# A change to a kernel

A Trainium2 kernel in Tile for eight cores. Each change is traced through the code before it is run; then its result is given, and at the end why.

## The inputs

From the reference program:

~~~python
kernel_name = 'mk_sandwich_d1_jaxref_r4_a0256f'
_drawn_inputs = setup_float32
def setup_float32(seed: int=0):
    np.random.seed(seed)
    _w = jnp.asarray
    def _L0_attn_setup():
        import jax, jax.numpy as jnp
        import numpy as np
        B, T, HID = (16, 128, 256)
        NH, NKV, D = (8, 4, 128)
        THETA = 10000.0
        def _rotate_half(x):
            x1, x2 = (x[..., :x.shape[-1] // 2], x[..., x.shape[-1] // 2:])
            return jnp.concatenate((-x2, x1), axis=-1)
        key = jax.random.key(0)
        k0, k1, k2, k3, k4 = jax.random.split(key, 5)
        s = 0.02
        return {'hidden_states': jax.random.normal(k0, (B, T, HID), dtype=jnp.float32), 'Wq': s * jax.random.normal(k1, (HID, NH * D), dtype=jnp.float32), 'Wk': s * jax.random.normal(k2, (HID, NKV * D), dtype=jnp.float32), 'Wv': s * jax.random.normal(k3, (HID, NKV * D), dtype=jnp.float32), 'Wo': s * jax.random.normal(k4, (NH * D, HID), dtype=jnp.float32)}
    _L0_attn_in = _L0_attn_setup()
    def _L0_ffn_setup():
        import jax, jax.numpy as jnp
        import numpy as np
        N_EXPERTS = 8
        TOP_K = 2
        D_MODEL = 256
        HIDDEN = 1024
        ROUTED_H = 256
        BATCH, SEQ = (2, 1024)
        key = jax.random.key(0)
        ks = jax.random.split(key, 8)
        std = 0.02
        return {'x': jax.random.normal(ks[0], (BATCH, SEQ, D_MODEL), dtype=jnp.float32), 'w12': std * jax.random.normal(ks[1], (N_EXPERTS, 2 * ROUTED_H, D_MODEL), dtype=jnp.float32), 'w3': std * jax.random.normal(ks[2], (N_EXPERTS, D_MODEL, ROUTED_H), dtype=jnp.float32), 'shared_w1': std * jax.random.normal(ks[3], (HIDDEN, D_MODEL), dtype=jnp.float32), 'shared_w2': std * jax.random.normal(ks[4], (HIDDEN, D_MODEL), dtype=jnp.float32), 'shared_w3': std * jax.random.normal(ks[5], (D_MODEL, HIDDEN), dtype=jnp.float32), 'router_w': std * jax.random.normal(ks[6], (N_EXPERTS, D_MODEL), dtype=jnp.float32), 'expert_bias': jnp.zeros((N_EXPERTS,), dtype=jnp.float32)}
    _L0_ffn_in = _L0_ffn_setup()
    _d = {'L0_attn_hidden_states': _L0_attn_in['hidden_states'], 'L0_attn_Wq': _L0_attn_in['Wq'], 'L0_attn_Wk': _L0_attn_in['Wk'], 'L0_attn_Wv': _L0_attn_in['Wv'], 'L0_attn_Wo': _L0_attn_in['Wo'], 'L0_ffn_w12': _L0_ffn_in['w12'], 'L0_ffn_w3': _L0_ffn_in['w3'], 'L0_ffn_shared_w1': _L0_ffn_in['shared_w1'], 'L0_ffn_shared_w2': _L0_ffn_in['shared_w2'], 'L0_ffn_shared_w3': _L0_ffn_in['shared_w3'], 'L0_ffn_router_w': _L0_ffn_in['router_w'], 'L0_ffn_expert_bias': _L0_ffn_in['expert_bias']}
    _x0 = _d['L0_attn_hidden_states']
    _d['L0_attn_hidden_states'] = jax.random.normal(jax.random.fold_in(jax.random.key(0), 1), (16, 512, 256), dtype=_x0.dtype)
    del _x0
    return _d
def setup_float32(seed=0):
    import zlib
    import numpy as np
    out = dict(_drawn_inputs(seed))
    spreads = {'L0_ffn_expert_bias': (0.0, 0.1)}
    factors = {}
    for name, (base, spread) in spreads.items():
        noise = np.random.default_rng([zlib.crc32(name.encode()), seed]).standard_normal(out[name].shape)
        drawn = base * np.exp(spread * noise) if base else spread * noise
        out[name] = jnp.asarray(drawn.astype(out[name].dtype))
    for name, factor in factors.items():
        out[name] = (out[name] * factor).astype(out[name].dtype)
    return out
def setup_inputs():
    return {k: jnp.asarray(v).astype(jnp.bfloat16) for k, v in setup_float32(0).items()}
~~~

## The kernel

This version passes the check below. Parts that the changes do not touch are left out, as marked.

~~~python
from contextlib import ExitStack
import numpy as np
import ml_dtypes
import concourse.bass as bass
from concourse import mybir
from concourse.libnrt import PhysicalAddress, logical_to_physical_core_id
from concourse.replica_groups import get_dma_mask_from_physical
BF = mybir.dt.bfloat16
F = mybir.dt.float32
I32 = mybir.dt.int32
U32 = mybir.dt.uint32
ALU = mybir.AluOpType
ACT = mybir.ActivationFunctionType
ET = mybir.EngineType
AX = mybir.AxisListType
EPS = 1e-5
NH, NKV, T, HID, E = 8, 4, 512, 256, 8
SCALE = 1.0 / float(np.sqrt(128.0))
# ... lines 19 to 24 left out
def rope_tables():
    d = np.arange(64, dtype=np.float64) * 2.0 / 128.0
    inv = 1.0 / 10000.0**d
    ang = np.outer(inv, np.arange(T, dtype=np.float64))
# ... lines 29 to 35 left out
def kernel(tc, ins, outs):
# ... lines 37 to 44 left out
    rx = nc.dram_tensor("rx", [7, 8, 128, 256], BF)
    es = ExitStack()
    with es:
        W = es.enter_context(tc.sbuf_pool(name="w", bufs=1))
        A = es.enter_context(tc.sbuf_pool(name="act", bufs=1))
        P = es.enter_context(tc.psum_pool(name="ps", bufs=1))
        att = ExitStack()
        Q = att.enter_context(tc.sbuf_pool(name="att", bufs=2))
        M = es.enter_context(tc.sbuf_pool(name="tmp", bufs=2, side="right"))
        def big(dt=F, n=1024):
            return P.tile([128, n], dt, name="big", tag="big", bufs=2)
        def sm(dt=F, n=512):
            return P.tile([128, n], dt, name="sm", tag="sm", bufs=4)
        es.enter_context(tc.manual_schedule(engines={ET.SP, ET.PE, ET.Pool, ET.DVE, ET.Activation}))
        xs = A.tile([128, 8, 256], BF, name="xs")
# ... lines 60 to 64 left out
        cs = W.tile([128, 2, T], BF, name="cs")
        wo = W.tile([128, 8, 256], BF, name="wo")
# ... lines 67 to 69 left out
        nc.sync.dma_start(out=xs[:, 0:2, :], in_=xv[:, 0:2, :])
        nc.scalar.dma_start(out=xs[:, 2:4, :], in_=xv[:, 2:4, :])
        nc.sync.dma_start(out=wk[:], in_=ins["L0_attn_Wk"][:, :].rearrange("(k p) n -> p k n", p=128))
        nc.scalar.dma_start(out=cst[:], in_=c_d[:, :])
        nc.sync.dma_start(out=xs[:, 4:8, :], in_=xv[:, 4:8, :])
# ... lines 75 to 79 left out
        ident, upper, ones = cst[:, 0:128], cst[:, 128:256], cst[:, 256:384]
        cosT, sinT = cs[:, 0, :], cs[:, 1, :]
        w1T = W.tile([128, 2, 1024], BF, name="w1T")
        w2T = W.tile([128, 2, 1024], BF, name="w2T")
# ... lines 84 to 86 left out
        neghalf = W.tile([128, 8], F, name="neghalf")
# ... lines 88 to 92 left out
        nc.vector.memset(neghalf[:], -0.5)
        nc.scalar.activation(out=warm[:], in_=epst[:, 0:1], func=ACT.Sqrt)
        pw = sm()
        for _ in range(18):
            nc.tensor.matmul(pw[:, 0:256], lhsT=zero[:, 0:128], rhs=zero[:], start=True, stop=True)
        vsb = Q.tile([128, 8, 4, 130], BF, name="vsb", bufs=1)
        nc.gpsimd.memset(vsb[:, :, :, 128:129], 1.0)
        def load_early():
            nc.sync.dma_start(out=wo[:], in_=ins["L0_attn_Wo"][:, :].rearrange("(k p) n -> p k n", p=128))
            nc.sync.dma_start_transpose(out=w1T[:], in_=ins["L0_ffn_shared_w1"][:, :])
            nc.sync.dma_start_transpose(out=w2T[:], in_=ins["L0_ffn_shared_w2"][:, :])
        def load_late():
            nc.sync.dma_start(out=rc[:], in_=rc_d[:, :])
            nc.sync.dma_start(out=biasb[:], in_=ins["L0_ffn_expert_bias"][:].rearrange("(o e) -> o e", o=1).broadcast_to([128, 8]))
            for b in range(2):
                nc.sync.dma_start(out=XS[b][:, :].rearrange("(n p) d -> p n d", p=128), in_=zero[:, None, :].broadcast_to([128, NT, 256]))
            nc.sync.dma_start_transpose(out=w3T[:], in_=ins["L0_ffn_shared_w3"][:, :])
# ... lines 110 to 127 stand in the diff
            rs = M.tile([128, 4], F, name="rs1")
            for n in range(4):
                stats(xs[:, 4 * b + n, :], mv[:, n, :])
            nc.scalar.activation(out=rs[:], in_=mv[:, :, 1], func=ACT.Sqrt, bias=epst[:, 0:1])
            nc.vector.reciprocal(out=rs[:], in_=rs[:])
            for n in range(4):
                nc.vector.tensor_scalar(out=xh[:, n, :], in0=xs[:, 4 * b + n, :], scalar1=mv[:, n, 0:1], scalar2=rs[:, n : n + 1], op0=ALU.subtract, op1=ALU.mult)
            return xh
        def ln_turn(b, xh, hh):
            pt = sm(BF, 1024)
            for n in (2 * hh, 2 * hh + 1):
                for k in range(2):
                    o = k * 256 + (n - 2 * hh) * 128
                    nc.tensor.transpose(pt[:, o : o + 128], xh[:, n, k * 128 : (k + 1) * 128], ident)
            c0 = b * 512 + hh * 256
            nc.scalar.copy(out=xT[:, :, c0 : c0 + 256], in_=pt[:, 0:512].rearrange("p (k t) -> p k t", k=2))
        turning = []
        def turn_step():
            if turning:
                turning.pop(0)()
        def qk_chunk(b, c, pool_t2):
            p = big()
            for i in range(2):
                h = 2 * c + i
# ... lines 152 to 158 stand in the diff
            nc.sync.dma_start(out=swp[0:64], in_=raw[64:128])
            nc.sync.dma_start(out=swp[64:128], in_=raw[0:64])
# ... lines 161 to 172 stand in the diff
            def pooled():
                second()
                turning.insert(1, both)
            turning.append(pooled if pool_t2 else rest)
        def v_tile(b, n):
# ... lines 178 to 184 stand in the diff
                yield
                if ci in (1, 2):
# ... lines 187 to 193 stand in the diff
        def attn(b):
            def score(g, widths, ptiles):
                p = big()
                tot = sum(w for _, w in widths)
                pt = Q.tile([128, 2, tot], BF, name=f"pt{widths[0][0]}", bufs=3)
# ... lines 199 to 205 stand in the diff
                for j, w in widths:
                    nc.gpsimd.affine_select(out=pt[:, :, off : off + 128], in_=pt[:, :, off : off + 128], pattern=[[0, 2], [1, 128]], compare_op=ALU.is_ge, fill=0.0, base=0, channel_multiplier=-1)
                    ptiles.append((pt, off))
                    off += w
            def weighted(g, i, ptiles):
                po = sm()
                for h in range(2):
# ... lines 213 to 223 stand in the diff
                yield
            for g in range(4):
                cur = []
                for w, rows in zip(PARTS, ((0, 1), (2,), (3,))):
                    if g < 3:
                        score(g + 1, w, cur)
                    for i in rows:
                        weighted(g, i, prev)
                    yield
                prev = cur
        def range_flag():
            ok = A.tile([128, 64], F, name="ok")
            okb = A.tile([128, 64], BF, name="okb")
            flat = rl[:].rearrange("p b n -> p (b n)")
            nc.vector.tensor_scalar(out=ok[:], in0=flat, scalar1=1e-20, scalar2=None, op0=ALU.is_ge)
            nc.vector.scalar_tensor_tensor(out=okb[:], in0=flat, scalar=1e30, in1=ok[:], op0=ALU.is_le, op1=ALU.mult)
            yield
            pf = sm()
            nc.tensor.matmul(pf[0:1, 0:64], lhsT=ones[:, 0:1], rhs=okb[:], start=True, stop=True)
            cnt = A.tile([1, 1], F, name="okc")
            nc.vector.tensor_reduce(out=cnt[:], in_=pf[0:1, 0:64], axis=AX.X, op=ALU.add)
            bad = flag["bad"] = A.tile([1, 1], I32, name="bad")
# ... lines 246 to 281 stand in the diff
            oTs, pas, rsa = {}, {}, {}
# ... lines 283 to 291 stand in the diff
                pa = pas[i] = sm()
                for h in range(8):
                    nc.tensor.matmul(pa[:, 0:256], lhsT=oTs[i][:, h, :], rhs=wo[:, h, :], start=(h == 0), stop=(h == 7))
                stats(pa[:, 0:256], mva[:, i, :])
                rsa[i] = rstd_of(mva[:, i, 1:2], 1, f"a{n}")
            def residual(i):
                n = 4 * b + i
                nc.vector.scalar_tensor_tensor(out=x1[:, n, :], in0=pas[i][:, 0:256], scalar=rsa[i][:], in1=xs[:, n, :], op0=ALU.mult, op1=ALU.add)
                stats(x1[:, n, :], mvb[:, i, :])
                rsb[i] = rstd_of(mvb[:, i, 1:2], 1, f"b{n}")
                nc.vector.scalar_tensor_tensor(out=nca[:, n : n + 1], in0=mva[:, i, 0:1], scalar=-1.0, in1=rsa[i][:], op0=ALU.mult, op1=ALU.mult)
            def normal(i):
                n = 4 * b + i
                nc.vector.tensor_scalar(out=xh2[:, n, :], in0=x1[:, n, :], scalar1=mvb[:, i, 0:1], scalar2=rsb[i][:], op0=ALU.subtract, op1=ALU.mult)
            def flip(i):
                n = 4 * b + i
                pt = sm(BF, 1024)
                for k in range(2):
                    nc.tensor.transpose(pt[:, k * 128 : (k + 1) * 128], xh2[:, n, k * 128 : (k + 1) * 128], ident)
                nc.scalar.copy(out=x2T[:, :, n * 128 : (n + 1) * 128], in_=pt[:, 0:256].rearrange("p (k t) -> p k t", k=2))
            fs = {"T": turn, "A": project, "B": residual, "C": normal, "F": flip}
            for slot in "T0 T1 A0 T2 A1 B0 T3 A2 B1 C0 A3 B2 C1 F0 B3 C2 F1 C3 F2 F3".split():
                fs[slot[0]](int(slot[1]))
                yield slot
        gate = A.tile([128, 8, 2], F, name="gate")
        idx = A.tile([128, 8, 2], I32, name="idx")
        eis = {}
        keep = {}
        def kept(name, b, shape, dt):
            if (name, b) not in keep:
                keep[name, b] = A.tile(shape, dt, name=f"{name}{b}")
            return keep[name, b]
        def route(b):
            pr = sm()
            for i in range(4):
                for k in range(2):
                    nc.tensor.matmul(pr[:, i * 8 : (i + 1) * 8], lhsT=x2T[:, k, (4 * b + i) * 128 : (4 * b + i + 1) * 128], rhs=rT[:, k, 0:8], start=(k == 0), stop=(k == 1))
            sc = kept("sc", b, [128, 4, 8], F)
            nc.scalar.activation(out=sc[:], in_=pr[:, 0:32].rearrange("p (i e) -> p i e", i=4), func=ACT.Tanh, scale=0.5)
            yield
            nc.vector.tensor_scalar(out=sc[:], in0=sc[:], scalar1=0.5, scalar2=0.5, op0=ALU.mult, op1=ALU.add)
            sel = M.tile([128, 4, 8], F, name="sel")
            nc.vector.tensor_tensor(out=sel[:], in0=sc[:], in1=biasb[:, None, :].broadcast_to([128, 4, 8]), op=ALU.add)
            m8 = M.tile([128, 4, 8], F, name="m8")
            mi = M.tile([128, 4, 8], U32, name="mi")
# ... lines 337 to 341 left out
            mf = M.tile([128, 4, 2], F, name="mf")
            nc.vector.tensor_copy(out=mf[:], in_=mi[:, :, 0:2])
            oh = kept("oh", b, [128, 4, 2, 8], F)
            nc.vector.tensor_tensor(out=oh[:], in0=mf[:, :, :, None].broadcast_to([128, 4, 2, 8]), in1=rc[:, None, None, 0:8].broadcast_to([128, 4, 2, 8]), op=ALU.is_equal)
            ohs = kept("ohs", b, [128, 4, 8], BF)
            nc.vector.tensor_tensor(out=ohs[:], in0=oh[:, :, 0, :], in1=oh[:, :, 1, :], op=ALU.add)
            yield
            pc = sm()
# ... lines 350 to 355 left out
            gt = M.tile([128, 8, 4], F, name="gt")
            nc.vector.tensor_tensor(out=gt[:], in0=pc[:, 32:40, None].broadcast_to([128, 8, 4]), in1=rc[:, None, 8:12].broadcast_to([128, 8, 4]), op=ALU.is_gt)
            nt = M.tile([128, 8], F, name="nt")
            nc.vector.tensor_reduce(out=nt[:], in_=gt[:], axis=AX.X, op=ALU.add)
            yield
            cm = M.tile([128, 8, 8], F, name="cm")
            nc.vector.tensor_tensor(out=cm[:], in0=nt[:, None, :].broadcast_to([128, 8, 8]), in1=rc[:, 12:76].rearrange("p (a b) -> p a b", a=8), op=ALU.mult)
            first = M.tile([128, 8], F, name="first")
            nc.vector.tensor_reduce(out=first[:], in_=cm[:], axis=AX.X, op=ALU.add)
            pm = M.tile([128, 4, 8], F, name="pm")
            nc.vector.scalar_tensor_tensor(out=pm[:], in0=first[:, None, :].broadcast_to([128, 4, 8]), scalar=128.0, in1=pc[:, 0:32].rearrange("p (i e) -> p i e", i=4), op0=ALU.mult, op1=ALU.add)
            yield
            pp = M.tile([128, 4, 2, 8], F, name="pp")
            nc.vector.tensor_tensor(out=pp[:], in0=oh[:], in1=pm[:, :, None, :].broadcast_to([128, 4, 2, 8]), op=ALU.mult)
            pf = M.tile([128, 4, 2], F, name="pf")
            nc.vector.tensor_reduce(out=pf[:], in_=pp[:], axis=AX.X, op=ALU.add)
            nc.vector.tensor_copy(out=idx[:, 4 * b : 4 * b + 4, :], in_=pf[:])
            yield
            last = M.tile([1, 8], F, name="last")
            nc.vector.tensor_tensor(out=last[:], in0=first[0:1, :], in1=nt[0:1, :], op=ALU.add)
            le = M.tile([1, 15, 8], F, name="le")
            nc.vector.tensor_tensor(out=le[:], in0=rc[0:1, 76:91, None].broadcast_to([1, 15, 8]), in1=last[:, None, :].broadcast_to([1, 15, 8]), op=ALU.is_ge)
            ef = M.tile([1, 16], F, name="ef")
            nc.vector.tensor_reduce(out=ef[:, 0:15], in_=le[:], axis=AX.X, op=ALU.add)
            ei = A.tile([1, 16], I32, name=f"ei{b}")
# ... lines 381 to 383 left out
            tg = M.tile([128, 4, 2, 8], F, name="tg")
            nc.vector.tensor_tensor(out=tg[:], in0=oh[:], in1=sc[:, :, None, :].broadcast_to([128, 4, 2, 8]), op=ALU.mult)
            nc.vector.tensor_reduce(out=gate[:, 4 * b : 4 * b + 4, :], in_=tg[:], axis=AX.X, op=ALU.add)
            yield
            sc_ins = []
            for i in range(4):
                for k in range(2):
                    n = 4 * b + i
                    d = nc.gpsimd.indirect_dma_start(out=XS[b][:, :], out_offset=bass.IndirectOffsetOnAxis(ap=idx[:, n, k : k + 1], axis=0), in_=xh2[:, n, :], in_offset=None)
# ... lines 393 to 397 left out
        hs_of = {}
        def shared_h(b):
            ts = slice(b * 512, (b + 1) * 512)
            hs = hs_of[b] = kept("hs", b, [128, 8, 512], BF)
            for j in range(8):
                p = big()
                for half in range(2):
                    for k in range(2):
                        wsrc = (w1T if half == 0 else w2T)[:, k, j * 128 : (j + 1) * 128]
                        nc.tensor.matmul(p[:, half * 512 : (half + 1) * 512], lhsT=wsrc, rhs=x2T[:, k, ts], start=(k == 0), stop=(k == 1))
                s = M.tile([128, 512], BF, name="silu", bufs=3)
                nc.scalar.activation(out=s[:], in_=p[:, 0:512], func=ACT.Silu)
                nc.vector.tensor_tensor(out=hs[:, j, :], in0=s[:], in1=p[:, 512:1024], op=ALU.mult)
                yield
        def shared_y(b, i, stop):
            py = sm()
            for j in range(8):
                nc.tensor.matmul(py[:, 0:256], lhsT=hs_of[b][:, j, i * 128 : (i + 1) * 128], rhs=w3T[:, j, :], start=(j == 0), stop=stop and j == 7)
            return py
        def sparse_load(b):
            xg = C.tile([128, 2, NT * 128], BF, name=f"xg{b}", bufs=1)
# ... lines 419 to 421 left out
        def sparse(b, xg):
            ev = {}
            def load_ids(u):
                if u < len(pairs):
                    t0, w = pairs[u]
                    _, vals = nc.values_load_multi_w_load_instructions(eis[b][0:1, t0 : t0 + w], engines=[ET.PE], min_val=0, max_val=7, skip_runtime_bounds_check_because="a count of experts clamped to 7")
# ... lines 428 to 430 left out
            def up(u):
                t0, w = pairs[u]
                p = big()
                for q in range(w):
                    t = t0 + q
                    for k in range(2):
                        nc.tensor.matmul(p[:, q * 512 : (q + 1) * 512], lhsT=xg[:, k, t * 128 : (t + 1) * 128], rhs=weT[:, bass.ds(ev[t], 1), k * 512 : (k + 1) * 512].rearrange("p o m -> p (o m)"), start=(k == 0), stop=(k == 1))
                pv = p[:].rearrange("p (q m) -> p q m", q=2)
                s = M.tile([128, 2, 256], BF, name="silu", bufs=3)
                nc.scalar.activation(out=s[:, 0:w, :], in_=pv[:, 0:w, 0:256], func=ACT.Silu)
                hps[u] = C.tile([128, 2, 256], BF, name="hp", bufs=3)
                nc.vector.tensor_tensor(out=hps[u][:, 0:w, :], in0=s[:, 0:w, :], in1=pv[:, 0:w, 256:512], op=ALU.mult)
            def flip(u):
                w = pairs[u][1]
                pt = sm(BF, 1024)
                for q in range(w):
                    for k in range(2):
                        nc.tensor.transpose(pt[:, (2 * q + k) * 128 : (2 * q + k + 1) * 128], hps[u][:, q, k * 128 : (k + 1) * 128], ident)
                hTs[u] = C.tile([128, 4, 128], BF, name="hT", bufs=3)
                nc.vector.tensor_copy(out=hTs[u][:, 0 : 2 * w, :], in_=pt[:, 0 : 256 * w].rearrange("p (a t) -> p a t", t=128))
            def down(u):
                t0, w = pairs[u]
                py = sm()
                for q in range(w):
                    for k in range(2):
                        nc.tensor.matmul(py[:, q * 256 : (q + 1) * 256], lhsT=hTs[u][:, 2 * q + k, :], rhs=weT[:, bass.ds(ev[t0 + q], 1), 1024 + k * 256 : 1024 + (k + 1) * 256].rearrange("p o m -> p (o m)"), start=(k == 0), stop=(k == 1))
                ys = C.tile([128, 2, 256], BF, name="ys", bufs=3)
                nc.scalar.copy(out=ys[:, 0:w, :], in_=py[:, 0 : 256 * w].rearrange("p (q d) -> p q d", d=256))
# ... lines 459 to 471 left out
        def gather(b, i):
            yg = C.tile([128, 2, 256], BF, name="yg", bufs=4)
            for k in range(2):
                n = 4 * b + i
                nc.gpsimd.indirect_dma_start(out=yg[:, k, :], out_offset=None, in_=YS[b][:, :], in_offset=bass.IndirectOffsetOnAxis(ap=idx[:, n, k : k + 1], axis=0))
            return yg
        mvy = A.tile([128, 8, 2], F, name="mvy")
        rsy = {}
        def gate_diag(n):
            dg = C.tile([128, 2, 128], BF, name="dg", bufs=4)
            for k in range(2):
                nc.vector.tensor_scalar(out=dg[:, k, :], in0=ident, scalar1=gate[:, n, k : k + 1], scalar2=None, op0=ALU.mult)
            return dg
        def add_routed(n, py, dg, yg, tail, held=None):
            if held is not None:
                nc.tensor.matmul(py[:, 0:256], lhsT=ident, rhs=held, start=True, stop=False)
            for k in range(2):
                nc.tensor.matmul(py[:, 0:256], lhsT=dg[:, k, :], rhs=yg[:, k, :], start=False, stop=(k == 1))
            stats(py[:, 0:256], mvy[:, n, :])
            if tail:
                rsy[n] = A.tile([128, 1], F, name=f"rsy{n}")
                nc.scalar.activation(out=rsy[n][:], in_=mvy[:, n, 1:2], func=ACT.Sqrt, bias=epst[:, 0:1])
                nc.vector.reciprocal(out=rsy[n][:], in_=rsy[n][:])
            else:
                rsy[n] = rstd_of(mvy[:, n, 1:2], 1, f"y{n}")
        def finish(n, py):
            acc = C.tile([128, 256], F, name="acc")
            cb = M.tile([128, 1], F, name="cb")
            nc.vector.scalar_tensor_tensor(out=acc[:], in0=py[:, 0:256], scalar=rsy[n][:], in1=x1[:, n, :], op0=ALU.mult, op1=ALU.add)
            nc.vector.scalar_tensor_tensor(out=cb[:], in0=mvy[:, n, 0:1], scalar=rsy[n][:], in1=nca[:, n : n + 1], op0=ALU.mult, op1=ALU.subtract, reverse1=True)
            nc.scalar.activation(out=osend[:, n, :], in_=acc[:], func=ACT.Identity, bias=cb[:])
        def step(gen, count=1):
            for _ in range(count):
                next(gen, None)
        def drain(gen):
            for _ in gen:
                pass
# ... lines 509 to 519 stand in the diff
        ln_turn(1, xh_1, 1)
        step(q0, 2)
        for _ in range(4):
            turn_step()
            step(q0)
        for _ in range(10):
            turn_step()
            step(q1)
        load_early()
        a0 = attn(0)
        for t in range(15):
            turn_step()
            step(a0)
        while turning:
            turn_step()
        load_late()
        prt = sm(BF, 1024)
        for k in range(2):
            nc.tensor.transpose(prt[:, k * 16 : k * 16 + 8], rw[:, k * 128 : (k + 1) * 128], ident[0:8, 0:8])
        nc.vector.tensor_copy(out=rT[:, :, 0:8], in_=prt[:, 0:32].rearrange("p (k e) -> p k e", k=2)[:, :, 0:8])
        a1, p0, r0 = attn(1), post(0), route(0)
# ... lines 541 to 567 stand in the diff
            py = shared_y(0, y0[0], True)
            nc.scalar.copy(out=ysh[:, y0[0], :], in_=py[:, 0:256])
            y0[0] += 1
        for what in plan.split():
            if what == "y":
                held_y()
            else:
                step({"p": p1, "r": r0, "s": r0, "t": r1, "h": h0}[what])
        drain(h0)
        drain(p1)
        drain(r0)
# ... lines 579 to 619 stand in the diff
                                osend[:, a:z, :],
                                remote_sem=cc.sems[pi],
                                pid=dst.pnc,
# ... lines 623 to 638 stand in the diff
                pys[i] = shared_y(1, i, False)
                add_routed(4 + i, pys[i], dgs[i], yg1[i], True)
                if i:
                    finish(3 + i, pys[i - 1])
                if i == 2:
# ... lines 644 to 647 stand in the diff
~~~

## The check

Each version is built for the chip and then run in the instruction-level simulator with its race detector on. The run must end, and the outputs must be finite and agree with the reference within bounds. A version can fail by a data race, a semaphore race, a deadlock, NaN or inf, wrong values, a read of memory that it has not written, or a refusal by the build. The simulator fills memory that was never written with NaN and refuses most reads of bytes that still belong to an earlier tile. Tile gives a tile its slot at its first write; tiles of one tag take their slots in the order in which the code first writes them, while other ready work may be reordered; a deadlock over slots is found when the kernel is built.

## Change 1, to the kernel above

~~~diff
--- before.py
+++ after.py
@@ -110,18 +110,20 @@
             for e in range(8):
                 nc.sync.dma_start_transpose(out=weT[:, e, 0:1024].rearrange("p (k h) -> p k h", k=2), in_=ins["L0_ffn_w12"][e, :, :])
                 nc.sync.dma_start_transpose(out=weT[:, e, 1024:1536].rearrange("p (k h) -> p k h", k=2), in_=ins["L0_ffn_w3"][e, :, :])
-        def rstd_of(var_ap, n, tag):
+        def rstd_into(r, var_ap, n):
             ve = M.tile([128, n], F, name="ve", tag=f"ve{n}", bufs=4)
             nc.gpsimd.tensor_tensor(out=ve[:], in0=var_ap, in1=epst[:, 0:n], op=ALU.add)
+            nc.gpsimd.tensor_tensor(out=r[:], in0=ve[:], in1=neghalf[:, 0:n], op=ALU.pow)
+        def rstd_of(var_ap, n, tag):
             r = A.tile([128, n], F, name="rs" + tag)
-            nc.gpsimd.tensor_tensor(out=r[:], in0=ve[:], in1=neghalf[:, 0:n], op=ALU.pow)
+            rstd_into(r, var_ap, n)
             return r
         def stats(src, mv_out):
             st = M.tile([128, 6], F, name="st", bufs=4)
             nc.vector.bn_stats(out=st[:], in_=src)
             nc.vector.bn_aggr(out=mv_out, in_=st[:])
         xT = A.tile([128, 2, 1024], BF, name="xT")
-        qk = Q.tile([128, 2, 12, T], BF, name="qk", bufs=1)
+        qk = Q.tile([128, 8, 3, T], BF, name="qk", bufs=1)
         def ln_in(b):
             mv = A.tile([128, 4, 2], F, name=f"mv1_{b}")
             xh = Q.tile([128, 4, 256], BF, name="xh")
@@ -152,7 +154,7 @@
                 for k in range(2):
                     wsrc = wq[:, k, h * 128 : (h + 1) * 128] if h < 8 else wk[:, k, (h - 8) * 128 : (h - 7) * 128]
                     nc.tensor.matmul(p[:, i * 512 : (i + 1) * 512], lhsT=wsrc, rhs=xT[:, k, b * 512 : (b + 1) * 512], start=(k == 0), stop=(k == 1))
-            sl = slice(2 * c, 2 * c + 2)
+            dst = qk[:, 4 * b + c, 0:2, :] if c < 4 else qk[:, 4 * b + 2 * c - 8 : 4 * b + 2 * c - 6, 2, :]
             raw = Q.tile([128, 2, T], BF, name="raw", bufs=3)
             swp = Q.tile([128, 2, T], BF, name="swp", bufs=7)
             nc.scalar.copy(out=raw[:], in_=p[:].rearrange("p (i t) -> p i t", i=2))
@@ -161,12 +163,12 @@
             cb = cosT[:, None, :].broadcast_to([128, 2, T])
             sb = sinT[:, None, :].broadcast_to([128, 2, T])
             t2 = Q.tile([128, 2, T], BF, name="t2", bufs=3)
-            nc.vector.tensor_tensor(out=qk[:, b, sl, :], in0=raw[:], in1=cb, op=ALU.mult)
+            nc.vector.tensor_tensor(out=dst, in0=raw[:], in1=cb, op=ALU.mult)
             def second():
                 eng = nc.gpsimd if pool_t2 else nc.vector
                 eng.tensor_tensor(out=t2[:], in0=swp[:], in1=sb, op=ALU.mult)
             def both():
-                nc.vector.tensor_tensor(out=qk[:, b, sl, :], in0=qk[:, b, sl, :], in1=t2[:], op=ALU.add)
+                nc.vector.tensor_tensor(out=dst, in0=dst, in1=t2[:], op=ALU.add)
             def rest():
                 second()
                 both()
@@ -178,7 +180,7 @@
             p = sm()
             for k in range(2):
                 nc.tensor.matmul(p[:], lhsT=xT[:, k, (4 * b + n) * 128 : (4 * b + n + 1) * 128], rhs=wv[:, k, :], start=(k == 0), stop=(k == 1))
-            nc.scalar.copy(out=vsb[:, 4 * b + n, :, 0:128], in_=p[:].rearrange("p (g d) -> p g d", g=4))
+            nc.scalar.copy(out=vsb[:, 4 * b : 4 * b + 4, n, 0:128], in_=p[:].rearrange("p (g d) -> p g d", g=4))
         def qkv(b):
             for ci, c in enumerate([4, 0, 1, 5, 2, 3]):
                 qk_chunk(b, c, ci in (1, 3, 5))
@@ -187,7 +189,7 @@
                     for n in (2 * ci - 2, 2 * ci - 1):
                         v_tile(b, n)
                         yield
-        osb = A.tile([128, 2, 4, 8, 128], BF, name="osb")
+        osb = A.tile([128, 8, 4, 2, 128], BF, name="osb")
         rl = A.tile([128, 2, 32], F, name="rl")
         rlv = rl[:].rearrange("p b (i h) -> p b i h", i=4)
         PARTS = ([(0, 512)], [(1, 384)], [(2, 256), (3, 128)])
@@ -199,7 +201,7 @@
                 for i in range(2):
                     off = 0
                     for j, w in widths:
-                        nc.tensor.matmul(p[:, i * 512 + off : i * 512 + off + w], lhsT=qk[:, b, 8 + g, j * 128 : (j + 1) * 128], rhs=qk[:, b, 2 * g + i, j * 128 : 512], start=True, stop=True)
+                        nc.tensor.matmul(p[:, i * 512 + off : i * 512 + off + w], lhsT=qk[:, 4 * b + g, 2, j * 128 : (j + 1) * 128], rhs=qk[:, 4 * b + g, i, j * 128 : 512], start=True, stop=True)
                         off += w
                 nc.scalar.activation(out=pt[:], in_=p[:].rearrange("p (i t) -> p i t", i=2)[:, :, 0:tot], func=ACT.Exp, scale=SCALE)
                 off = 0
@@ -213,11 +215,11 @@
                     for j in range(i + 1):
                         pt, off = ptiles[j]
                         s = off + (i - j) * 128
-                        nc.tensor.matmul(po[:, h * 129 : (h + 1) * 129], lhsT=pt[:, h, s : s + 128], rhs=vsb[:, 4 * b + j, g, 0:129], start=(j == 0), stop=(j == i))
+                        nc.tensor.matmul(po[:, h * 129 : (h + 1) * 129], lhsT=pt[:, h, s : s + 128], rhs=vsb[:, 4 * b + g, j, 0:129], start=(j == 0), stop=(j == i))
                 pov = po[:, 0:258].rearrange("p (h d) -> p h d", h=2)
                 r2 = rlv[:, b, i, 2 * g : 2 * g + 2]
                 nc.vector.reciprocal(out=r2, in_=pov[:, :, 128])
-                nc.vector.tensor_tensor(out=osb[:, b, i, 2 * g : 2 * g + 2, :], in0=pov[:, :, 0:128], in1=r2[:, :, None].broadcast_to([128, 2, 128]), op=ALU.mult)
+                nc.vector.tensor_tensor(out=osb[:, 4 * b + g, i, :, :], in0=pov[:, :, 0:128], in1=r2[:, :, None].broadcast_to([128, 2, 128]), op=ALU.mult)
             prev = []
             for w in PARTS:
                 score(0, w, prev)
@@ -246,36 +248,77 @@
             nc.vector.tensor_scalar(out=bad[:], in0=cnt[:], scalar1=BAD_AT, scalar2=None, op0=ALU.is_lt)
             yield
         flag = {}
-        def attn_true_max(b):
-            for h in range(8):
-                g = h // 2
-                for i in range(4):
-                    n = (i + 1) * 128
-                    p = sm()
-                    nc.tensor.matmul(p[:, 0:n], lhsT=qk[:, b, h, i * 128 : n], rhs=qk[:, b, 8 + g, 0:n], start=True, stop=True)
-                    s = Q.tile([128, 512], F, name="fs", tag="t2", bufs=3)
-                    nc.scalar.copy(out=s[:, 0:n], in_=p[:, 0:n])
-                    nc.gpsimd.affine_select(out=s[:, i * 128 : n], in_=s[:, i * 128 : n], pattern=[[-1, 128]], compare_op=ALU.is_ge, fill=-3.0e38, base=0, channel_multiplier=1)
-                    m = M.tile([128, 1], F, name="fm")
-                    nc.vector.tensor_reduce(out=m[:], in_=s[:, 0:n], axis=AX.X, op=ALU.max)
-                    nc.vector.tensor_scalar(out=s[:, 0:n], in0=s[:, 0:n], scalar1=m[:], scalar2=None, op0=ALU.subtract)
-                    pe = Q.tile([128, 1024], BF, name="fp", tag="raw", bufs=3)
-                    nc.scalar.activation(out=pe[:, 0:n], in_=s[:, 0:n], func=ACT.Exp, scale=SCALE)
-                    tp = sm(BF, 1024)
-                    for j in range(i + 1):
-                        nc.tensor.transpose(tp[:, j * 128 : (j + 1) * 128], pe[:, j * 128 : (j + 1) * 128], ident)
-                    ts = Q.tile([128, 1024], BF, name="ft", tag="raw", bufs=3)
-                    nc.vector.tensor_copy(out=ts[:, 0:n], in_=tp[:, 0:n])
-                    po = sm()
-                    for j in range(i + 1):
-                        nc.tensor.matmul(po[:, 0:129], lhsT=ts[:, j * 128 : (j + 1) * 128], rhs=vsb[:, 4 * b + j, g, 0:129], start=(j == 0), stop=(j == i))
-                    rr = M.tile([128, 1], F, name="fr")
-                    nc.vector.reciprocal(out=rr[:], in_=po[:, 128:129])
-                    nc.vector.tensor_scalar(out=osb[:, b, i, h, :], in0=po[:, 0:128], scalar1=rr[:], scalar2=None, op0=ALU.mult)
+        def one(ap):
+            return ap.rearrange("p o d -> p (o d)")
+        def attn_true_max():
+            with tc.For_i(0, 8) as bg:
+                for r in range(2):
+                    for i in range(4):
+                        n = (i + 1) * 128
+                        p = sm()
+                        nc.tensor.matmul(p[:, 0:n], lhsT=one(qk[:, bass.ds(bg, 1), r, i * 128 : n]), rhs=one(qk[:, bass.ds(bg, 1), 2, 0:n]), start=True, stop=True)
+                        s = Q.tile([128, 512], F, name="fs", tag="t2", bufs=3)
+                        nc.scalar.copy(out=s[:, 0:n], in_=p[:, 0:n])
+                        nc.gpsimd.affine_select(out=s[:, i * 128 : n], in_=s[:, i * 128 : n], pattern=[[-1, 128]], compare_op=ALU.is_ge, fill=-3.0e38, base=0, channel_multiplier=1)
+                        m = M.tile([128, 1], F, name="fm")
+                        nc.vector.tensor_reduce(out=m[:], in_=s[:, 0:n], axis=AX.X, op=ALU.max)
+                        nc.vector.tensor_scalar(out=s[:, 0:n], in0=s[:, 0:n], scalar1=m[:], scalar2=None, op0=ALU.subtract)
+                        pe = Q.tile([128, 1024], BF, name="fp", tag="raw", bufs=3)
+                        nc.scalar.activation(out=pe[:, 0:n], in_=s[:, 0:n], func=ACT.Exp, scale=SCALE)
+                        tp = sm(BF, 1024)
+                        for j in range(i + 1):
+                            nc.tensor.transpose(tp[:, j * 128 : (j + 1) * 128], pe[:, j * 128 : (j + 1) * 128], ident)
+                        ts = Q.tile([128, 1024], BF, name="ft", tag="raw", bufs=3)
+                        nc.vector.tensor_copy(out=ts[:, 0:n], in_=tp[:, 0:n])
+                        po = sm()
+                        for j in range(i + 1):
+                            nc.tensor.matmul(po[:, 0:129], lhsT=ts[:, j * 128 : (j + 1) * 128], rhs=one(vsb[:, bass.ds(bg, 1), j, 0:129]), start=(j == 0), stop=(j == i))
+                        rr = M.tile([128, 1], F, name="fr")
+                        nc.vector.reciprocal(out=rr[:], in_=po[:, 128:129])
+                        nc.vector.tensor_scalar(out=one(osb[:, bass.ds(bg, 1), i, r, :]), in0=po[:, 0:128], scalar1=rr[:], scalar2=None, op0=ALU.mult)
+        def post_again():
+            with tc.For_i(0, 4) as i:
+                pt = sm(BF, 1024)
+                for h in range(8):
+                    nc.tensor.transpose(pt[:, h * 128 : (h + 1) * 128], one(osb[:, h // 2, bass.ds(i, 1), h % 2, :]), ident)
+                oT = Q.tile([128, 8, 128], BF, name="fo", tag="t2", bufs=3)
+                nc.scalar.copy(out=oT[:], in_=pt[:].rearrange("p (h t) -> p h t", h=8))
+                pa = sm()
+                for h in range(8):
+                    nc.tensor.matmul(pa[:, 0:256], lhsT=oT[:, h, :], rhs=wo[:, h, :], start=(h == 0), stop=(h == 7))
+                ma, mb = M.tile([128, 2], F, name="fma"), M.tile([128, 2], F, name="fmb")
+                ra, rb = M.tile([128, 1], F, name="fra"), M.tile([128, 1], F, name="frb")
+                xa = M.tile([128, 256], F, name="fxa", bufs=1)
+                stats(pa[:, 0:256], ma[:])
+                rstd_into(ra, ma[:, 1:2], 1)
+                nc.vector.scalar_tensor_tensor(out=xa[:], in0=pa[:, 0:256], scalar=ra[:], in1=one(xs[:, bass.ds(i, 1), :]), op0=ALU.mult, op1=ALU.add)
+                stats(xa[:], mb[:])
+                rstd_into(rb, mb[:, 1:2], 1)
+                nc.vector.tensor_copy(out=one(x1[:, bass.ds(i, 1), :]), in_=xa[:])
+                nc.vector.scalar_tensor_tensor(out=nca[:, bass.ds(i, 1)], in0=ma[:, 0:1], scalar=-1.0, in1=ra[:], op0=ALU.mult, op1=ALU.mult)
+                xb = M.tile([128, 256], BF, name="fxb", bufs=1)
+                nc.vector.tensor_scalar(out=xb[:], in0=xa[:], scalar1=mb[:, 0:1], scalar2=rb[:], op0=ALU.subtract, op1=ALU.mult)
+                nc.vector.tensor_copy(out=one(xh2[:, bass.ds(i, 1), :]), in_=xb[:])
+                pf = sm(BF, 1024)
+                for k in range(2):
+                    nc.tensor.transpose(pf[:, k * 128 : (k + 1) * 128], xb[:, k * 128 : (k + 1) * 128], ident)
+                for k in range(2):
+                    nc.scalar.copy(out=x2T[:, k, bass.ds(i * 128, 128)], in_=pf[:, k * 128 : (k + 1) * 128])
+        def shared_h_again(b, units):
+            hs = hs_of[b]
+            with tc.For_i(0, units) as j:
+                p = big()
+                for half in range(2):
+                    for k in range(2):
+                        nc.tensor.matmul(p[:, half * 512 : (half + 1) * 512], lhsT=(w1T, w2T)[half][:, k, bass.ds(j * 128, 128)], rhs=x2T[:, k, b * 512 : (b + 1) * 512], start=(k == 0), stop=(k == 1))
+                s = M.tile([128, 512], BF, name="silu", bufs=3)
+                nc.scalar.activation(out=s[:], in_=p[:, 0:512], func=ACT.Silu)
+                nc.vector.tensor_tensor(out=one(hs[:, bass.ds(j, 1), :]), in0=s[:], in1=p[:, 512:1024], op=ALU.mult)
         x1 = A.tile([128, 8, 256], F, name="x1")
         nca = A.tile([128, 8], F, name="nca")
         xh2 = A.tile([128, 8, 256], BF, name="xh2")
         x2T = A.tile([128, 2, 1024], BF, name="x2T")
+        turns = {}
         def post(b):
             mva = A.tile([128, 4, 2], F, name=f"mva{b}")
             mvb = A.tile([128, 4, 2], F, name=f"mvb{b}")
@@ -283,9 +326,11 @@
             def turn(i):
                 pt = sm(BF, 1024)
                 for h in range(8):
-                    nc.tensor.transpose(pt[:, h * 128 : (h + 1) * 128], osb[:, b, i, h, :], ident)
-                oTs[i] = M.tile([128, 8, 128], BF, name="oT")
+                    nc.tensor.transpose(pt[:, h * 128 : (h + 1) * 128], osb[:, 4 * b + h // 2, i, h % 2, :], ident)
+                if i not in oTs:
+                    oTs[i] = M.tile([128, 8, 128], BF, name="oT")
                 nc.scalar.copy(out=oTs[i][:], in_=pt[:].rearrange("p (h t) -> p h t", h=8))
+            turns[b] = turn
             rsb = {}
             def project(i):
                 n = 4 * b + i
@@ -509,11 +554,11 @@
         def own_store(a, z):
             nc.sync.dma_start(out=out[a * 128 : z * 128, :].rearrange("(n p) d -> p n d", p=128), in_=osend[:, a:z, :])
         xh_0 = ln_in(0)
+        ln_turn(0, xh_0, 0)
+        ln_turn(0, xh_0, 1)
         xh_1 = ln_in(1)
         nc.scalar.activation(out=warm[:], in_=epst[:, 0:1], func=ACT.Exp)
         q0, q1 = qkv(0), qkv(1)
-        ln_turn(0, xh_0, 0)
-        ln_turn(0, xh_0, 1)
         step(q0, 2)
         ln_turn(1, xh_1, 0)
         step(q0, 2)
@@ -541,27 +586,29 @@
         for t in range(15):
             step(p0, 2)
             step(a1)
-            if t >= 12:
+            if t >= 13:
                 step(r0)
         drain(a1)
-        h0, f = shared_h(0), range_flag()
+        h0, f, p1 = shared_h(0), range_flag(), post(1)
         step(f)
         step(h0)
         step(f)
-        step(h0)
-        rv = nc.values_load(flag["bad"][0:1, 0:1], engines=[ET.PE, ET.Activation, ET.DVE, ET.Pool], min_val=0, max_val=1, skip_runtime_bounds_check_because="a comparison result")
+        step(p1, 2)
+        step(r0)
+        step(h0, 2)
+        rv = nc.values_load(flag["bad"][0:1, 0:1], min_val=0, max_val=1, skip_runtime_bounds_check_because="a comparison result")
         with tc.If(rv > 0):
-            attn_true_max(0)
-            attn_true_max(1)
-            drain(post(0))
-            again = shared_h(0)
-            step(again, 2)
+            attn_true_max()
+            post_again()
+            shared_h_again(0, 3)
+            turns[1](0)
+            turns[1](1)
             again = route(0)
             step(again, 3)
         att.close()
         C = es.enter_context(tc.sbuf_pool(name="moe", bufs=2))
-        p1, r1 = post(1), route(1)
-        plan = "p p h p r p p p h r p p p h r p p p h r p p p h r p p p h p p s s s s s s s s t h t y t y t y t y t"
+        r1 = route(1)
+        plan = "p p r p p h r p p p r s h p p r s p s p h s p s r p s h p s p s h p p p t h t y t y t y t y t t t"
         y0 = [0]
         ysh = C.tile([128, 4, 256], BF, name="ysh", bufs=1)
         def held_y():
@@ -579,41 +626,46 @@
         xg0 = sparse_load(0)
         s0 = sparse(0, xg0)
         step(s0)
-        step(r1, 2)
         drain(r1)
         step(s0, 3)
         xg1 = sparse_load(1)
         drain(s0)
         yg0 = [gather(0, i) for i in range(4)]
+        dg0 = [gate_diag(i) for i in range(4)]
         s1 = sparse(1, xg1)
-        drain(s1)
+        step(s1, 9)
+        pys = {}
         h1 = shared_h(1)
-        step(h1)
-        pys = {}
-        yg1 = []
-        dg0 = [gate_diag(i) for i in range(4)]
-        for i in range(4):
+        def routed_0(i):
             pys[i] = sm()
             add_routed(i, pys[i], dg0[i], yg0[i], False, held=ysh[:, i, :])
-            yg1.append(gather(1, i))
-            step(h1)
-            finish(i, pys[i])
+        routed_0(0)
+        step(s1)
+        routed_0(1)
+        finish(0, pys[0])
+        drain(s1)
+        step(h1)
+        routed_0(2)
+        finish(1, pys[1])
+        step(h1)
+        routed_0(3)
+        finish(2, pys[2])
+        step(h1)
+        finish(3, pys[3])
         own_store(0, 4)
         rxp = rx[:, :, :, :].rearrange("r n p d -> r p n d")
         od = out.rearrange("(r n p) d -> r n p d", p=128, n=8)
         pieces = [(0, 4), (4, 6), (6, 8)]
         with tc.collective(replica_groups=[list(range(8))], shared_outs=[rx[:, :, :, :]], shared_ins=[xg1[:]], sems=len(pieces)) as cc:
-            def ship(which):
+            def ship(sends, takes):
                 for arm in tc.SwitchCoreId([ET.Pool, ET.SP]):
                     rank = arm.logical % 8
                     base = arm.logical - rank
                     def phys(r):
                         return PhysicalAddress.from_phys(logical_to_physical_core_id(base + r, arm.node_id_4), node_id=arm.node_id_4)
-                    if not rank and 0 in which:
-                        cc.wait_entry_barrier(synchronizes=[])
-                    for pi in which:
-                        a, z = pieces[pi]
-                        if rank:
+                    if rank:
+                        for pi in sends:
+                            a, z = pieces[pi]
                             dst = phys(0)
                             cc.remote_dma(
                                 rxp[rank - 1, :, a:z, :],
@@ -623,16 +675,18 @@
                                 routing_id=dst.rid,
                                 dma_engine_mask=get_dma_mask_from_physical(arm.pa.phys, dst.phys),
                             )
-                        else:
-                            tot = sum(bin(get_dma_mask_from_physical(phys(r).phys, arm.pa.phys)).count("1") for r in range(1, 8))
-                            cc.wait_inc(cc.sems[pi], tot, acquire=[rx[:, a:z, :, :]])
-                            if pi == 0:
-                                for r in range(1, 8):
-                                    nc.sync.dma_start(out=od[r, a:z, :, :], in_=rx[r - 1, a:z, :, :])
-                            else:
-                                nc.sync.dma_start(out=od[1:8, a:z, :, :], in_=rx[:, a:z, :, :])
-            ship([0])
+                        continue
+                    if 0 in takes:
+                        cc.wait_entry_barrier(synchronizes=[])
+                    tot = sum(bin(get_dma_mask_from_physical(phys(r).phys, arm.pa.phys)).count("1") for r in range(1, 8))
+                    for pi in takes:
+                        a, z = pieces[pi]
+                        cc.wait_inc(cc.sems[pi], tot, acquire=[rx[:, a:z, :, :]])
+                        nc.sync.dma_start(out=od[1:8, a:z, :, :], in_=rx[:, a:z, :, :])
+            ship([0], [])
+            yg1 = [gather(1, i) for i in range(4)]
             drain(h1)
+            ship([], [0])
             nc.scalar.activation(out=warm[:], in_=epst[:, 0:1], func=ACT.Sqrt)
             dgs = [gate_diag(4 + i) for i in range(4)]
             for i in range(4):
@@ -644,4 +698,4 @@
                     own_store(4, 6)
             finish(7, pys[3])
             own_store(6, 8)
-            ship([1, 2])
+            ship([1, 2], [1, 2])
~~~

### Trace

1. Diff in order.
- `rstd_of` splits into `rstd_into` plus an `A` tile; tag `ve{n}` is unchanged.
- `qk` becomes `[128, 8, 3, T]`, `osb` `[128, 8, 4, 2, 128]`, and `vsb` swaps the meaning of its two middle indices.
- `attn_true_max` becomes a `For_i` over 8; `post_again` (4 trips) and `shared_h_again` are new; `fxa`, `fxb`, `fma`, `fmb`, `fra`, `frb` are new `M` tiles, and `fo` uses tag `t2`.
- `turn` keeps an existing `oTs[i]`, and `turns` publishes it.
- `ln_turn(0, ...)` moves before `ln_in(1)`.
- `r0` starts at `t >= 13`; `p1` starts before the `If`; `values_load` loses its engine list; the plan changes.
- The tail interleaves `s1`, `routed_0`, `finish` and `h1`. `ship` takes sends and takes, and `gather(1, i)` moves after the first ship.

2. Does every `qk` read land on its write? Chunk c=0, b=0 writes `qk[:, 0, 0:2, :]`, heads 0 and 1. Chunk c=3, b=1 writes `qk[:, 7, 0:2, :]`, heads 6 and 7. Chunk c=4 writes `qk[:, 4b:4b+2, 2, :]`, keys 0 and 1; c=5 writes `4b+2:4b+4`. `score` reads `qk[:, 4 * b + g, 2, ...]` and `qk[:, 4 * b + g, i, ...]`. All 24 rows of 512 are covered, and `dst` is `[128, 2, 512]` either way, matching `raw` and `t2`.

3. `vsb`: `v_tile(1, 3)` writes `vsb[:, 4:8, 3, 0:128]` from four groups of 128. `weighted` reads `vsb[:, 4 * b + g, j, 0:129]`, so first index 4b+g and second the key tile. Column 128 is set to one over the whole tile. `osb[:, 4b+g, i, :, :]` is written as `[128, 2, 128]`, and `turn` reads `4b + h//2, i, h % 2`: h=7 gives group 3, half 1. These agree.

4. The moved `ln_turn(0, ...)` needs `xh_0`, `ident` and `xT`. The `ln_in(0)` call precedes it, and `cst` is loaded early. `xh` has two buffers and `ln_in(1)` uses the second. Closed.

5. Is `turns[1]` defined before the `If` uses it? `post` is a generator, so its body runs only at the first step. `step(p1, 2)` runs T0 and T1 before the `If`, which sets `turns[1]` and both `oTs`. `oT` has two buffers. `p0` had 30 steps for its 20 slots, so its A3 has already been issued. Inside the `If`, `turns[1](0)` and `turns[1](1)` rewrite the same two tiles, and A0 comes later. `osb` for b=1 is complete, as `drain(a1)` precedes it.

6. The `If` body. `bad` compares a count with `BAD_AT`; ordinary sums leave it zero, but the body must still build. Loop addressing uses `bass.ds(bg, 1)` followed by merging a size-1 dim, the form in which `weT` is read. `qk[:, ds, r, i*128:n]` merges to `[128, 128]`, and `vsb[:, ds, j, 0:129]` to `[128, 129]`. GpSimd touches only SBUF (`s`, `ve`, `ra`). `post_again` holds at most three `sm` tiles per trip against four buffers. `x2T[:, k, ds(i*128, 128)]` ends at 512 for i=3. `rstd_into(ra, ma[:, 1:2], 1)` writes `ra` before its read. The engine list is dropped because `For_i` involves all engines; the value now reaches SP too, as far as printed lines show.

7. Step counts before the `If`. `r0` steps at t=13, t=14 and once more: three, equal to `step(again, 3)`. `F3` of `p0`, its 20th slot, is issued at t=9, before the route reads `x2T`. `h0` takes 1+2 = 3 units, and `shared_h_again(0, 3)` redoes three. Whether `pc` is live here depends on yields in left-out lines 337 to 341, but the count of three is the same as before the change.

8. Plan. Letters p: 2, 4, 7, 9, then single ones to 15, then three more: 18. With T0 and T1 that is 20, so `F3` is issued before the first `t`. Thus `route(1)` reads `x2T` columns 512 to 1023 after they are written. Letters h: six, five needed after three, and all eight units precede the first `y`. The four `y` give `y0` 0 to 3. `drain(r1)` completes `r1` before `sparse_load(1)`.

9. Does SBUF still hold? Approximate bytes per partition: the `W` tiles that can be sized come to about 52 KiB (`weT` 24576, if 8×1536 bf16). `A` is about 62 KiB: `osb` 16384, two `hs` 16384, `x1` 8192, five tiles of 4096, small ones. `Q` is 24576+8320+4096+6144+14336+6144+15360 = 78976. `M` is about 11.5 KiB plus the new 1024+512+about 256. That gives roughly 205 KiB of the about 208 KiB usable that the Trainium skill's SBUF page states. Several shapes are left out, so the sum is not exact; growth is under 2 KiB and no overflow is shown.

10. PSUM slots in the tail. `routed_0(0)` holds one `sm`; `step(s1)` may add a flip and a down; `routed_0(1)` makes four, then `finish(0)` frees the first. If the drain emitted many units with `pys[1]` live, would a slot block? `pys[1]` holds one of four, and the drained tiles free themselves by their copies. Under strict rotation a fourth allocation there would block on `finish(1)`; 15 tiles in pairs make 8 units, and nine plus one steps plausibly leave two downs and a flip. The loop at lines 459 to 471 is left out, so this stays a small residue. Later, `pys[2]` and `finish(1)` alternate with at most two live.

11. `yg`: four buffers; all four `add_routed` calls precede `gather(1, i)`, so slots free in order. `drain(s1)` still precedes the gathers of `YS[1]`. `dg0` reads `gate` rows 0 to 3, finished by `drain(r0)`. `own_store(0, 4)` follows `finish(3)`.

12. Ship. First call: ranks 1 to 7 send piece 0 of `osend[:, 0:4]`, written by then; rank 0 does nothing. Second: rank 0 waits for the entry barrier, then `cc.sems[0]` to `tot`, then stores. The third handles pieces 1 and 2. Could rank 0's later barrier wait hold up senders in a cycle? Work between is only local gathers and `h1`, waiting on no peer, so it ends. Each piece has its own semaphore and one full-total wait, so partial counts of different pieces never mix. `xg1`, the last transposing load, is still named in `shared_ins`, so the hazard of transposes beside remote writes, which the Trainium skill's hang page describes, keeps its guard. The piece 0 store is `[7, 4, 128, 256]` on both sides.

13. Weighing. The relayouts agree in every index, the plan counts come out exact, and the send path keeps its waits. The riskiest new access is `route(1)` reading `x2T` after the reshuffled plan, closed by the 18 `p` letters before the first `t`. Left over are the build of loops within an `If`, tight SBUF, and the slot count around `drain(s1)`. The forecast is a pass.

Verdict before the run: it passes the check (chance of passing: 75 in 100).

### Result

The version passed the check.

## Why change 1 passed

A near version deadlocked:

~~~text
concourse.bass_interp.DeadlockException: Deadlock detected!
Tile oT_1384 (needed by I-1363, BassTileLoopBlock from kernel.py::280) is waiting for a slot of tag 'oT' (without tag= or offset=, a tile's tag is its name) of pool 'tmp' (bufs=2); all of that tag's slots are held by oT_1116, oT_1127.
If the tiles on a line above must be live at the same time, raise bufs= for their tag or give some of them another tag.
Core 0, ins I-1423, BassTileLoopBlock from kernel.py::309 deadlocked waiting for instruction I-1421, InstTensorCopy from kernel.py::306 to complete in instruction I-1423
[cut]
~~~

From that version to this one:

~~~diff
--- before.py
+++ after.py
@@ -282,5 +282,5 @@
                 for h in range(8):
                     nc.tensor.transpose(pt[:, h * 128 : (h + 1) * 128], one(osb[:, h // 2, bass.ds(i, 1), h % 2, :]), ident)
-                oT = M.tile([128, 8, 128], BF, name="oT")
+                oT = Q.tile([128, 8, 128], BF, name="fo", tag="t2", bufs=3)
                 nc.scalar.copy(out=oT[:], in_=pt[:].rearrange("p (h t) -> p h t", h=8))
                 pa = sm()
@@ -609,5 +609,5 @@
         C = es.enter_context(tc.sbuf_pool(name="moe", bufs=2))
         r1 = route(1)
-        plan = "p p r p p h r p p p r s h p p r s p s p h s p s r p s h p s p s h p p t h t y t y t y t y t t t"
+        plan = "p p r p p h r p p p r s h p p r s p s p h s p s r p s h p s p s h p p p t h t y t y t y t y t t t"
         y0 = [0]
         ysh = C.tile([128, 4, 256], BF, name="ysh", bufs=1)
~~~

The riskiest place is the slot that `post_again` needs inside the `If`. `step(p1, 2)` runs T0 and T1 of `post(1)` beforehand, so `oTs[0]` and `oTs[1]` take both slots of tag `oT` (`M`, bufs=2). They stay live until A0 and A1 read them in `project`, which the code issues only after the `If`. `turns[1](0)` and `turns[1](1)` rewrite the same tiles, because of `if i not in oTs`, and need no new slot.

The near version allocated `M.tile([128, 8, 128], BF, name="oT")` in `post_again`. Its message says `oT_1384`, needed by a `BassTileLoopBlock`, waits while "all of that tag's slots are held by oT_1116, oT_1127". By the hunk's line numbers, line 280 is the loop of `post_again`. The two holders are the tiles of T0 and T1 of `post(1)`: `post(0)` had already issued A0 to A3, and no other printed line makes an `oT` tile. Their releases come after the `If`, which cannot finish without the slot. The other line that differs, with 18 instead of 17 `p` letters in `plan`, plays no part in this message: it puts `F3` of `post(1)` before the first `t`.

The passing line is `Q.tile([128, 8, 128], BF, name="fo", tag="t2", bufs=3)`. The rope users of `t2` were issued before, by the earlier `turn_step()` calls, and each `fs` tile has its last read within its own pass. `fo` is 2048 bytes per partition, like `t2`, and `att.close()` follows the `If`. The deciding rule, that a tile waits until a slot of its tag is free, comes from the message.

On a chip. No chip run of this version is shown, and a pass in the simulator leaves that open.

The trace in hindsight. The pass was foreseen, but the decisive slot was not examined. Step 1 noted "`fo` uses tag `t2`", and step 5 found `oT` with two buffers and A0 later, yet no step asked which tag `post_again` may use while both are held.

One false step: 12, "rank 0 waits for the entry barrier, then `cc.sems[0]` to `tot`". `cc.wait_inc` by default executes nothing; the store reading `rx`, named in `acquire=`, waits for the count.

Step 8's 18 plus 2 recounts to 20. Step 7 rested on left-out lines for `pc`, step 10 on left-out lines and "plausibly", step 12 on the left-out lines of `sparse_load`. The pass settles, for the simulator, step 9's space doubt, step 10's slot doubt and the build of loops in the `If`.

To carry over. When a generator's tiles are made before an `If` and consumed after it, count the slots of their tag that stay held, and check that every tag used by tiles allocated inside the `If` has enough slots free by then for those tiles.
